# A change to a kernel

A Trainium2 kernel in raw Bass. Each change is traced through the code before it is run; then its result is given, and at the end why.

## The inputs

From the reference program:

~~~python
kernel_name = 'mk_dlrm_tower_d1_rec_r8_0c36bf'
~~~

The reference program's inputs, by name, type and shape:

~~~text
dense_ctx: float32 [2048, 16]
ids: int32 [2048, 16]
tbl_0: float32 [12500, 16]
tbl_1: float32 [1250, 16]
tbl_2: float32 [1000, 16]
tbl_3: float32 [1250, 16]
tbl_4: float32 [12500, 16]
tbl_5: float32 [125000, 16]
tbl_6: float32 [125000, 16]
tbl_7: float32 [125000, 16]
tbl_8: float32 [1250, 16]
tbl_9: float32 [1000, 16]
tbl_10: float32 [12500, 16]
tbl_11: float32 [1000, 16]
tbl_12: float32 [1250, 16]
tbl_13: float32 [12500, 16]
tbl_14: float32 [1250, 16]
tbl_15: float32 [1250, 16]
r_x0: float32 [2048, 39, 16]
W_top1: float32 [272, 512]
b_top1: float32 [512]
W_top2: float32 [512, 256]
b_top2: float32 [256]
W_top3: float32 [256, 1]
L0_rec_w: float32 [16, 16, 16]
L0_rec_alpha: float32 [624, 16]
L0_rec_hv: float32 [16, 16, 1]
~~~

## The kernel

This version passes the check below.

~~~python
from contextlib import ExitStack
import numpy as np
import concourse.bass as bass
from concourse import mybir
F32 = mybir.dt.float32
F32R = mybir.dt.float32r
F16 = mybir.dt.float16
BF16 = mybir.dt.bfloat16
I32 = mybir.dt.int32
ALU = mybir.AluOpType
ACT = mybir.ActivationFunctionType
AX_X = mybir.AxisListType.X
P = 128
VOCAB = [12500, 1250, 1000, 1250, 12500, 125000, 125000, 125000, 1250, 1000, 12500, 1000, 1250, 12500, 1250, 1250]
B, F, H, D, K = 2048, 39, 16, 16, 16
S = len(VOCAB)
E = S * D
REP = F
BLOCK = S * D
J = 8
ONE_HOT = [2, 9, 11, 1, 3, 8, 12]
ONE_HOT_LATE = ONE_HOT[:6]
GATHERED = [s for s in range(S) if s not in ONE_HOT_LATE]
RC = 125
CHUNKS = [VOCAB[s] // RC for s in ONE_HOT]
CHUNK0 = [sum(CHUNKS[:n]) for n in range(len(ONE_HOT))]
NCHUNK = sum(CHUNKS)
NCHUNK_LATE = sum(CHUNKS[:len(ONE_HOT_LATE)])
PARTS = 3
TILES = B // P
HALF = B // 2
HT = HALF // P
GB = 256
TPG = GB // P
SLOTS = 8
GROUPS = B // GB
STAGES = 3
HP = H // 2
F8 = -(-F // 8)
FM = 32
MC = J // 2
NC = MC + 1
EXW = MC * P + P
XLP = (NC + 1) // 2
N1, N2 = 512, 256
DC = 16
def first_value(f):
    return BLOCK * f // REP
def spread_runs():
    runs = []
    for lo, hi in ((0, FM), (FM, F)):
        for odd in (0, 1):
            fs = list(range(lo + odd, hi, 2))
            while fs:
                n = 1
                while n < len(fs) and first_value(fs[n]) == first_value(fs[0]) + 13 * n:
                    n += 1
                n -= n > 1 and first_value(fs[n - 1]) + J > E
                width = min(J, E - first_value(fs[0]))
                runs.append((fs[0], n, first_value(fs[0]), width))
                fs = fs[n:]
    return runs
RUNS = spread_runs()
NSMALL, NSMALL_LATE = len(ONE_HOT), len(ONE_HOT_LATE)
LOOKUPS = [(n, c) for n in range(NSMALL) for c in range(CHUNKS[n])]
SPLIT_FIRST = CHUNK0[3]
TAKE_AT = 5
SUM_AT, OPERANDS_AT, BLAST_AT, COEF_AT = 7, 10, 14, 17
DENSE_AT = 45
LATE_FIRST = 14
LATE_STEPS = 11
def late_lookups(step):
    if step < 0:
        return range(LATE_FIRST)
    if step >= LATE_STEPS:
        return range(0)
    return range(LATE_FIRST + (NCHUNK_LATE - LATE_FIRST) * step // LATE_STEPS,
                 LATE_FIRST + (NCHUNK_LATE - LATE_FIRST) * (step + 1) // LATE_STEPS)
def gathered_tables(g):
    return [s for s in GATHERED if g >= GROUPS // 2 or s not in ONE_HOT]
def gathered_by(g):
    return sum(16 * TPG * len(gathered_tables(n)) for n in range(g % 2, g + 1, 2))
def shape_constants():
    e = np.arange(F * BLOCK).reshape(F, D, D)
    first = np.array([first_value(f) for f in range(F)])[:, None, None, None]
    slot = (e[:, :, None, :] // REP) == first + np.arange(J)[None, None, :, None]
    slot_mask = np.zeros((F8 * 8, D, P), np.float32)
    slot_mask[0:F] = slot.reshape(F, D, P)
    slot_mask = slot_mask.reshape(F8, P, P).transpose(1, 0, 2).reshape(P, F8 * P)
    slot_block = (np.arange(P)[:, None] // D == np.arange(J)[None]).astype(np.float32)
    rows = np.arange(P)
    half = np.stack([rows // FM % 2 == 0, rows // FM % 2 == 1, rows // 64 == 0, rows // 64 == 1], 1)
    table_row = np.concatenate([np.arange(P)[:, None] * c + np.arange(c) for c in CHUNKS], 1)
    return slot_mask, np.concatenate([slot_block, half, table_row], 1).astype(np.float32)
def dlrm_tower(nc, ids, ids_t, small_tables, tables, x0_g, dense_t, alpha, w_hv, w1z, w1d, w2, b2, w3,
               slot_mask, masks, y):
    with ExitStack() as ctx:
        def sb(name, shape, dt=F32):
            return ctx.enter_context(nc.sbuf_tensor(name, shape, dt))
        def sem(name):
            return ctx.enter_context(nc.semaphore(name))
        ident = sb("ident", [P, P])
        ids_sb = sb("ids_sb", [P, TILES, S], I32)
        e_all = sb("e_all", [P, TILES * E])
        spread = sb("spread", [P, 2, TPG, EXW])
        xl = sb("xl", [P, 2, NC, GB])
        x0_main = sb("x0_main", [P, 2, HP, GB])
        x0_last = sb("x0_last", [P, 2, HP, GB])
        prod = sb("prod", [P, NC, HP, GB])
        coef = sb("coef", [P, NC, HP, 2 * K])
        z_sb = sb("z_sb", [P, 2, 2, GB])
        h1_sb = sb("h1_sb", [P, N1 // P, GB])
        h2_sb = sb("h2_sb", [P, N2 // P, GB])
        y_sb = sb("y_sb", [P, GROUPS, GB // 4])
        dense_sb = sb("dense_sb", [P, B], F32R)
        w1z_sb = sb("w1z_sb", [P, 2, N1])
        w1d_sb = sb("w1d_sb", [P, N1], F32R)
        w2_sb = sb("w2_sb", [P, N1 // P, N2])
        b2_sb = sb("b2_sb", [P, N2 // P])
        w3_sb = sb("w3_sb", [P, N2 // P])
        masks_sb = sb("masks_sb", [P, J + 4 + NCHUNK])
        block_sb, half_sb, row_sb = masks_sb[:, 0:J], masks_sb[:, J:J + 4], masks_sb[0:RC, J + 4:J + 4 + NCHUNK]
        parts = sb("parts", [RC, NCHUNK, PARTS, D], BF16)
        ids_h = sb("ids_h", [RC, NSMALL, B], F16)
        onehot = sb("onehot", [RC, SLOTS, HALF], BF16)
        alpha_sb = sb("alpha_sb", [P, F8, K])
        w_hv_sb = sb("w_hv_sb", [P, K * H + K])
        wh_sb = sb("wh_sb", [P, K, H])
        bsum_sb = sb("bsum_sb", [P, F + 1, K])
        arena = prod[:, :, :, :].rearrange("p c h b -> p (c h b)")
        at = [0]
        def early(n):
            at[0] += n
            assert at[0] <= NC * HP * GB
            return arena[:, at[0] - n:at[0]]
        mask_sb = early(F8 * P)
        alpha_block = early(F8 * 8 * K).rearrange("p (c f k) -> p c f k", c=F8, f=8)
        wblock = early(K * J * H).rearrange("p (k j h) -> p k j h", k=K, j=J)
        blast = early(K * 2 * 8 * J).rearrange("p (k h f j) -> p k h f j", k=K, h=2, j=J)
        table_sb = early(NCHUNK * D)[0:RC, :].rearrange("p (c d) -> p c d", d=D)
        rest_sb = early((NCHUNK - SPLIT_FIRST) * D)[0:RC, :].rearrange("p (c d) -> p c d", d=D)
        ids_i = early(STAGES * HALF)[0:RC, :].bitcast(I32).rearrange("p (a b) -> p a b", a=STAGES)
        dense_f = [spread[:, a, :, :].rearrange("p t c -> p (t c)")[:, 0:HALF] for a in range(2)]
        w1d_f = z_sb[:, 0, :, :].rearrange("p a b -> p (a b)")
        bank = [ctx.enter_context(nc.psum_tensor(f"bank{i}", [P, 512], F32)) for i in range(8)]
        z_ps = bank[0:2]
        t_ps = bank[2:4]
        h1_ps = bank[4:6]
        h2_ps = h1_ps[1]
        y_ps = h1_ps[0]
        look_ps = bank[6:8]
        b_ps, c_ps, c4_ps = bank[0:2], bank[2], bank[3]
        prep_in = sem("prep_in")
        masks_in = sem("masks_in")
        coef_in = sem("coef_in")
        table_in = sem("table_in")
        mlp_in = sem("mlp_in")
        pads_done = sem("pads_done")
        dense_in = sem("dense_in")
        dense_zeroed = sem("dense_zeroed")
        dense_high = sem("dense_high")
        dense_low = sem("dense_low")
        ident_done = sem("ident_done")
        ids_in = sem("ids_in")
        staged = [sem(f"staged{i}") for i in range(STAGES)]
        ids_ready = sem("ids_ready")
        wh_done = sem("wh_done")
        alpha_spread = sem("alpha_spread")
        bsum_done = sem("bsum_done")
        bsum_copied = sem("bsum_copied")
        lhs_done = sem("lhs_done")
        c_done = sem("c_done")
        coef_done = sem("coef_done")
        split_step = sem("split_step")
        onehot_ready = sem("onehot_ready")
        onehot_used = sem("onehot_used")
        looked_up = sem("looked_up")
        gathered = [sem(f"gathered{i}") for i in range(2)]
        x0_in = [sem(f"x0_in{i}") for i in range(2)]
        spread_ready = sem("spread_ready")
        transposed = sem("transposed")
        xl_ready = sem("xl_ready")
        product_ready = sem("product_ready")
        contracted = sem("contracted")
        z_ready = sem("z_ready")
        h1_summed = sem("h1_summed")
        h1_ready = sem("h1_ready")
        h2_summed = sem("h2_summed")
        h2_ready = sem("h2_ready")
        y_summed = sem("y_summed")
        y_ready = sem("y_ready")
        stored = sem("stored")
        PREP_LOADS, MLP_LOADS, X0_LOADS, DENSE_LOADS = 2, 4, 4, 12
        block = ctx.enter_context(nc.Block())
        @block.sync
        def _(sp):
            sp.dma_start(table_sb, small_tables.rearrange("p (c d) -> p c d", d=D)).then_inc(table_in, 16)
            sp.dma_start(masks_sb[:, :], masks).then_inc(masks_in, 16)
            sp.dma_start(alpha_sb[:, :, :], alpha.rearrange("(c p) k -> p c k", p=P)).then_inc(prep_in, 16)
            sp.dma_start(mask_sb, slot_mask).then_inc(prep_in, 16)
            sp.dma_start(w_hv_sb[:, :], w_hv.unsqueeze(0).broadcast_to([J, D, K * H + K])).then_inc(coef_in, 16)
            sp.wait_ge(dense_zeroed, 3)
            for q in range(4):
                rows = slice(32 * q, 32 * q + DC + 1)
                for a in range(2):
                    sp.dma_start(dense_f[a][rows, :], dense_t[:, a * HALF:(a + 1) * HALF]).then_inc(dense_in, 16)
                sp.dma_start(w1d_f[rows, :], w1d).then_inc(dense_in, 16)
            def load_x0(g, p):
                if g >= 2:
                    sp.wait_ge(product_ready, NC * (g - 1))
                mine = x0_g[g:g + 1]
                for j in range(2):
                    sp.dma_start(x0_main[64 * j:64 * j + 2 * FM, p, :, :],
                                 mine[0, :, 0:FM, :]).then_inc(x0_in[p], 16)
                for odd in range(2):
                    sp.dma_start(x0_last[64 * odd:64 * odd + 64, p, :, :],
                                 mine[0, odd, FM:FM + 8, :].unsqueeze(1).broadcast_to(
                                     [8, J, HP * GB])).then_inc(x0_in[p], 16)
            load_x0(0, 0)
            load_x0(1, 1)
            sp.dma_start(w1z_sb[:, :, :], w1z.rearrange("(a p) n -> p a n", p=P)).then_inc(mlp_in, 16)
            sp.dma_start(w2_sb[:, :, :], w2.rearrange("(a p) n -> p a n", p=P)).then_inc(mlp_in, 16)
            sp.dma_start(w3_sb[:, :], w3.rearrange("(a p) n -> p (a n)", p=P),
                         allow_slow_non_contiguous=True).then_inc(mlp_in, 16)
            for g in range(2, GROUPS):
                load_x0(g, g % 2)
            sp.wait_ge(y_ready, GROUPS)
            sp.dma_start(y.rearrange("(g q b) a -> q g (b a)", g=GROUPS, q=4), y_sb[0:97:32, :, :]).then_inc(stored, 16)
            sp.wait_ge(stored, 16)
        @block.gpsimd
        def _(pool):
            pool.dma_start(ids_sb[:, :, :], ids.rearrange("(t p) s -> p t s", p=P)).then_inc(ids_in, 16)
            pool.memset(ident[:, :], 0.0).then_inc(ident_done, 1)
            pool.wait_ge(ident_done, 1)
            pool.affine_select(out=ident[:, :], in_=ident[:, :], compare_op=ALU.not_equal, fill=1.0, base=0,
                               pattern=[[-1, P]], channel_multiplier=1).then_inc(ident_done, 1)
            pool.wait_ge(ids_in, 16)
            for g in range(GROUPS):
                if g >= 2:
                    pool.wait_ge(gathered[g % 2], gathered_by(g - 2))
                for t in range(g * TPG, (g + 1) * TPG):
                    for s in gathered_tables(g):
                        pool.indirect_dma_start(
                            out=e_all[:, t * E + s * D:t * E + (s + 1) * D], out_offset=None,
                            in_=tables[s], in_offset=bass.IndirectOffsetOnAxis(ap=ids_sb[:, t, s:s + 1], axis=0),
                        ).then_inc(gathered[g % 2], 16)
        @block.scalar
        def _(act):
            def stage_ids(i):
                n, a = i % NSMALL, i // NSMALL
                act.dma_start(ids_i[:, i % STAGES, :], ids_t[n:n + 1, a * HALF:(a + 1) * HALF].broadcast_to(
                    [RC, HALF])).then_inc(staged[i % STAGES], 16)
            def cast_ids(i):
                n, a = i % NSMALL, i // NSMALL
                act.wait_ge(staged[i % STAGES], 16 * (i // STAGES + 1))
                act.activation(ids_h[:, n, a * HALF:(a + 1) * HALF], ids_i[:, i % STAGES, :], ACT.Copy).then_inc(ids_ready, 1)
                if i + STAGES < NSMALL + NSMALL_LATE:
                    act.wait_ge(ids_ready, i + 1)
                    stage_ids(i + STAGES)
            for i in range(STAGES):
                stage_ids(i)
            act.dma_start(b2_sb[:, :], b2.rearrange("(a p) -> p a", p=P), allow_slow_non_contiguous=True).then_inc(mlp_in, 16)
            for i in range(NSMALL):
                cast_ids(i)
            act.wait_ge(dense_in, 16 * DENSE_LOADS)
            for a in range(2):
                act.activation(dense_sb[:, a * HALF:(a + 1) * HALF], dense_f[a], ACT.Copy).then_inc(dense_high, 1)
            act.activation(w1d_sb[:, :], w1d_f, ACT.Copy).then_inc(dense_high, 1)
            for i in range(NSMALL, NSMALL + NSMALL_LATE):
                cast_ids(i)
            def spread_group(g, p):
                act.wait_ge(gathered[p], gathered_by(g))
                act.wait_ge(looked_up, NSMALL if g < GROUPS // 2 else NSMALL + NSMALL_LATE)
                last = None
                for f0, count, i0, width in RUNS:
                    for odd in range(2):
                        src = window(g, i0, count, width)
                        if f0 < FM:
                            dst = spread[:, p, :, 0:MC * P].rearrange("p t (j h f) -> p t j h f", j=J, h=2)[
                                :, :, 0:width, odd, f0:f0 + 2 * count - 1:2]
                        else:
                            dst = spread[:, p, :, MC * P:EXW].rearrange("p t (h f j) -> p t h f j", h=2, f=8)[
                                :, :, odd, f0 - FM:f0 - FM + 2 * count - 1:2, 0:width].rearrange("p t f j -> p t j f")
                        last = act.activation(dst, src, ACT.Copy)
                last.then_inc(spread_ready, 1)
            def window(g, i0, count, width):
                first = e_all[:, g * TPG * E + i0:g * TPG * E + i0 + 1]
                return bass.AP(first.tensor, first.offset, [list(first.ap[0]), [E, TPG], [1, width], [13, count]])
            def copy_xl(g, p):
                for i in range(XLP):
                    act.wait_ge(transposed, XLP * g + (i + 1))
                    n = min(2, NC - 2 * i)
                    act.activation(xl[:, p, 2 * i:2 * i + n, :],
                                   t_ps[(p + i) % 2][:, 0:n * GB].rearrange("p (a b) -> p a b", a=n),
                                   ACT.Copy).then_inc(xl_ready, 1)
            def relu1(m):
                for i in range(2):
                    act.wait_ge(h1_summed, 2 * m + (i + 1))
                    act.activation(h1_sb[:, 2 * i:2 * i + 2, :],
                                   h1_ps[i][:, :].rearrange("p (a b) -> p a b", a=2), ACT.Relu).then_inc(h1_ready, 1)
            def relu2(m):
                act.wait_ge(h2_summed, m + 1)
                for a in range(2):
                    act.activation(h2_sb[:, a, :], h2_ps[:, a * GB:(a + 1) * GB], ACT.Relu,
                                   bias=b2_sb[:, a:a + 1]).then_inc(h2_ready, 1)
            def copy_y(m):
                act.wait_ge(y_summed, m + 1)
                act.activation(y_sb[:, m, :], y_ps[:, 0:GB // 4], ACT.Copy).then_inc(y_ready, 1)
            def copy_z(g, p):
                act.wait_ge(contracted, NC * (g + 1))
                act.activation(z_sb[:, p, :, :], z_ps[p][:, :].rearrange("p (a b) -> p a b", a=2),
                               ACT.Copy).then_inc(z_ready, 1)
            act.wait_ge(pads_done, 1)
            act.wait_ge(mlp_in, 16 * MLP_LOADS)
            spread_group(0, 0)
            copy_xl(0, 0)
            spread_group(1, 1)
            for g in range(GROUPS):
                p = g % 2
                if g < GROUPS - 1:
                    copy_xl(g + 1, 1 - p)
                if g > 0:
                    relu1(g - 1)
                if g < GROUPS - 2:
                    spread_group(g + 2, p)
                if g > 0:
                    relu2(g - 1)
                    copy_y(g - 1)
                copy_z(g, p)
            relu1(GROUPS - 1)
            relu2(GROUPS - 1)
            copy_y(GROUPS - 1)
        @block.vector
        def _(dve):
            for a in range(2):
                dve.memset(dense_f[a], 0.0).then_inc(dense_zeroed, 1)
            dve.memset(w1d_f, 0.0).then_inc(dense_zeroed, 1)
            def split_dense():
                dve.wait_ge(dense_high, 3)
                for a in range(2):
                    cols = slice(a * HALF, (a + 1) * HALF)
                    dve.tensor_tensor(dense_sb[64:P, cols], dense_f[a][64:P, :], dense_sb[64:P, cols],
                                      ALU.subtract).then_inc(dense_low, 1)
                for q in (32, 96):
                    dve.tensor_tensor(w1d_sb[q:q + 32, :], w1d_f[q:q + 32, :], w1d_sb[q:q + 32, :],
                                      ALU.subtract).then_inc(dense_low, 1)
                dve.wait_ge(dense_low, 4)
                pads = spread[:, :, :, MC * P:EXW].rearrange("p a t (h c) -> p (a t) h c", h=2)
                dve.memset(pads[:, :, :, (F - FM) * J - 1:64], 0.0).then_inc(pads_done, 1)
            def split_tables(part, chunks):
                rows = table_sb[:, chunks, :]
                rest = rest_sb[:, 0:chunks.stop - chunks.start, :]
                dve.tensor_copy(parts[:, chunks, 0, :], rows).then_inc(split_step, 1)
                dve.wait_ge(split_step, 4 * part + 1)
                dve.tensor_tensor(rest, rows, parts[:, chunks, 0, :], ALU.subtract).then_inc(split_step, 1)
                dve.wait_ge(split_step, 4 * part + 2)
                dve.tensor_copy(parts[:, chunks, 1, :], rest).then_inc(split_step, 1)
                dve.wait_ge(split_step, 4 * part + 3)
                dve.tensor_tensor(parts[:, chunks, 2, :], rest, parts[:, chunks, 1, :], ALU.subtract).then_inc(split_step, 1)
            def spread_alpha():
                dve.wait_ge(prep_in, 16 * PREP_LOADS)
                dve.tensor_tensor(alpha_block, alpha_sb[:, :, :].unsqueeze(2).broadcast_to([P, F8, 8, K]),
                                  block_sb.unsqueeze(1).unsqueeze(3).broadcast_to([P, F8, 8, K]),
                                  ALU.mult).then_inc(alpha_spread, 1)
            def coef_operands():
                dve.wait_ge(coef_in, 16)
                dve.tensor_tensor(wh_sb[:, :, :], w_hv_sb[:, 0:K * H].rearrange("p (k h) -> p k h", k=K),
                                  w_hv_sb[:, K * H:].unsqueeze(2).broadcast_to([P, K, H]), ALU.mult).then_inc(wh_done, 1)
                dve.wait_ge(wh_done, 1)
                dve.tensor_tensor(wblock, wh_sb[:, :, :].unsqueeze(2).broadcast_to([P, K, J, H]),
                                  block_sb.unsqueeze(1).unsqueeze(3).broadcast_to([P, K, J, H]),
                                  ALU.mult).then_inc(lhs_done, 1)
            def spread_sums():
                dve.wait_ge(bsum_done, 1)
                dve.tensor_copy(bsum_sb[:, 0:FM, :],
                                b_ps[0][:, :].rearrange("p (f k) -> p f k", k=K)).then_inc(bsum_copied, 1)
                dve.tensor_copy(bsum_sb[:, FM:FM + 8, :],
                                b_ps[1][:, 0:8 * K].rearrange("p (f k) -> p f k", k=K)).then_inc(bsum_copied, 1)
                dve.wait_ge(bsum_copied, 2)
                for h in range(2):
                    dve.tensor_tensor(
                        blast[:, :, h, :, :], bsum_sb[:, FM:FM + 8, :].rearrange("p f k -> p k f").unsqueeze(3).broadcast_to([P, K, 8, J]),
                        block_sb.unsqueeze(1).unsqueeze(2).broadcast_to([P, K, 8, J]), ALU.mult).then_inc(lhs_done, 1)
            def copy_coef():
                dve.wait_ge(c_done, 1)
                for h in range(2):
                    dve.tensor_scalar(
                        coef[:, 0:MC, :, h * K:(h + 1) * K].rearrange("p c a k -> p (c a) k"),
                        c_ps[:, :].rearrange("p (k c) -> p c k", k=K), half_sb[:, h:h + 1], None,
                        ALU.mult).then_inc(coef_done, 1)
                    dve.tensor_scalar(
                        coef[:, MC, :, h * K:(h + 1) * K],
                        c4_ps[:, 0:K * H].rearrange("p (k a h) -> p h a k", k=K, h=2)[:, h], half_sb[:, 2 + h:3 + h], None,
                        ALU.mult).then_inc(coef_done, 1)
            def make_onehot(a, i):
                n, c = LOOKUPS[i]
                at = a * NCHUNK + i
                if at >= SLOTS:
                    dve.wait_ge(onehot_used, at - SLOTS + 1)
                if c == 0:
                    dve.wait_ge(ids_ready, a * NSMALL + n + 1)
                dve.tensor_scalar(onehot[:, at % SLOTS, :], ids_h[:, n, a * HALF:(a + 1) * HALF],
                                  row_sb[:, i:i + 1], None, ALU.is_equal).then_inc(onehot_ready, 1)
            def take_rows(a, n):
                dve.wait_ge(onehot_used, a * NCHUNK + CHUNK0[n] + CHUNKS[n])
                s = ONE_HOT[n]
                dve.tensor_reduce(
                    e_all[:, :].rearrange("p (t i) -> p t i", i=E)[:, a * HT:(a + 1) * HT, s * D:(s + 1) * D],
                    look_ps[(a * NSMALL + n) % 2][:, 0:HT * PARTS * D].rearrange("p (t c d) -> p t d c", t=HT, c=PARTS),
                    AX_X, ALU.add).then_inc(looked_up, 1)
            def lookup_step(a, i):
                make_onehot(a, i)
                n, c = LOOKUPS[i]
                if n > 0 and c == TAKE_AT:
                    take_rows(a, n - 1)
            dve.wait_ge(table_in, 16)
            split_tables(0, slice(0, SPLIT_FIRST))
            dve.wait_ge(masks_in, 16)
            for i in range(NCHUNK):
                lookup_step(0, i)
                if i == 3:
                    dve.wait_ge(split_step, 4)
                    split_tables(1, slice(SPLIT_FIRST, NCHUNK))
                if i == SUM_AT:
                    spread_alpha()
                if i == OPERANDS_AT:
                    coef_operands()
                if i == BLAST_AT:
                    spread_sums()
                if i == DENSE_AT:
                    split_dense()
            take_rows(0, NSMALL - 1)
            copy_coef()
            for i in late_lookups(-1):
                lookup_step(1, i)
            for g in range(GROUPS):
                p = g % 2
                dve.wait_ge(x0_in[p], 16 * X0_LOADS * (g // 2 + 1))
                for c in range(NC):
                    dve.wait_ge(xl_ready, XLP * g + (c // 2 + 1))
                    if g > 0:
                        dve.wait_ge(contracted, NC * (g - 1) + (c + 1))
                    x0 = x0_main if c < MC else x0_last
                    dve.tensor_tensor(prod[:, c, :, :], x0[:, p, :, :],
                                      xl[:, p, c, :].unsqueeze(1).broadcast_to([P, HP, GB]),
                                      ALU.mult).then_inc(product_ready, 1)
                    if NC * g + c > 0:
                        for i in late_lookups(NC * g + c - 1):
                            lookup_step(1, i)
                    if NC * g + c == LATE_STEPS:
                        take_rows(1, NSMALL_LATE - 1)
        @block.tensor
        def _(pe):
            def sum_alpha():
                pe.wait_ge(prep_in, 16 * PREP_LOADS)
                pe.wait_ge(alpha_spread, 1)
                for c in range(F8):
                    last = pe.matmul(b_ps[c // 4][:, c % 4 * P:(c % 4 + 1) * P], mask_sb[:, c * P:(c + 1) * P],
                                     alpha_block[:, c, :, :].rearrange("p f k -> p (f k)"), start=True, stop=True)
                last.then_inc(bsum_done, 1)
            def make_coef(k):
                if k == 0:
                    pe.wait_ge(bsum_copied, 2)
                    pe.wait_ge(lhs_done, 3)
                for j in range(2):
                    for odd in range(2):
                        row = 64 * j + 32 * odd
                        pe.matmul(c_ps[row:row + FM, k * MC * HP:(k + 1) * MC * HP], bsum_sb[:, 0:FM, k],
                                  wblock[:, k, j::2, odd::2], start=True, stop=True)
                last = pe.matmul(c4_ps[:, k * H:(k + 1) * H], blast[:, k, :, :, :].rearrange("p h f j -> p (h f j)"),
                                 wh_sb[:, k, :], start=True, stop=True)
                if k == K - 1:
                    last.then_inc(c_done, 1)
            def look_up(a, i):
                n, c = LOOKUPS[i]
                at = a * NCHUNK + i
                turn = a * NSMALL + n
                if c == 0 and turn >= 2:
                    pe.wait_ge(looked_up, turn - 1)
                pe.wait_ge(onehot_ready, at + 1)
                for t in range(HT):
                    last = pe.matmul(look_ps[turn % 2][:, t * PARTS * D:(t + 1) * PARTS * D],
                                     onehot[:, at % SLOTS, t * P:(t + 1) * P],
                                     parts[:, i, :, :].rearrange("p c d -> p (c d)"),
                                     start=(c == 0 and t == 0), stop=(c == CHUNKS[n] - 1), skip_group_check=True)
                last.then_inc(onehot_used, 1)
            pe.wait_ge(split_step, 4)
            made = 0
            for i in range(NCHUNK):
                if i == SPLIT_FIRST:
                    pe.wait_ge(split_step, 8)
                look_up(0, i)
                if i == SUM_AT:
                    sum_alpha()
                while made < K and i >= COEF_AT + made * (NCHUNK - 1 - COEF_AT) // (K - 1):
                    make_coef(made)
                    made += 1
            def transpose_values(g, p):
                pe.wait_ge(spread_ready, g + 1)
                for i in range(XLP):
                    if g > 0 or i >= 2:
                        pe.wait_ge(xl_ready, XLP * g + (i - 1))
                    for c in range(2 * i, min(2 * i + 2, NC)):
                        for t in range(TPG):
                            col = c % 2 * GB + t * P
                            last = pe.transpose(t_ps[(p + i) % 2][:, col:col + P],
                                                spread[:, p, t, c * P:(c + 1) * P], ident[:, :])
                    last.then_inc(transposed, 1)
            def contract(g, p, c):
                pe.wait_ge(product_ready, NC * g + (c + 1))
                for a in range(2):
                    for q in range(4):
                        last = pe.matmul(z_ps[p][32 * q:32 * q + 32, a * GB:(a + 1) * GB], coef[:, c, 4 * a + q, :],
                                         prod[:, c, 4 * a + q, :], start=(c == 0 and a == 0), stop=(c == NC - 1),
                                         skip_group_check=True)
                last.then_inc(contracted, 1)
            def layer1(m, p, i):
                if m > 0 and i == 0:
                    pe.wait_ge(y_ready, m)
                for a in range(2):
                    out = h1_ps[i][:, a * GB:(a + 1) * GB]
                    cols = slice((2 * i + a) * P, (2 * i + a + 1) * P)
                    pe.matmul(out, w1d_sb[:, cols], dense_sb[:, m * GB:(m + 1) * GB], start=True, stop=False)
                    pe.matmul(out, w1z_sb[:, 0, cols], z_sb[:, p, 0, :], start=False, stop=False)
                    last = pe.matmul(out, w1z_sb[:, 1, cols], z_sb[:, p, 1, :], start=False, stop=True)
                last.then_inc(h1_summed, 1)
            def layer2(m):
                pe.wait_ge(h1_ready, 2 * m + 2)
                for a in range(2):
                    for c in range(N1 // P):
                        last = pe.matmul(h2_ps[:, a * GB:(a + 1) * GB], w2_sb[:, c, a * P:(a + 1) * P],
                                         h1_sb[:, c, :], start=(c == 0), stop=(c == N1 // P - 1))
                last.then_inc(h2_summed, 1)
            def layer3(m):
                pe.wait_ge(h2_ready, 2 * m + 2)
                for a in range(2):
                    for q in range(4):
                        last = pe.matmul(y_ps[32 * q:32 * q + 1, 0:GB // 4], w3_sb[:, a:a + 1],
                                         h2_sb[:, a, q * (GB // 4):(q + 1) * (GB // 4)], start=(a == 0), stop=(a == 1))
                last.then_inc(y_summed, 1)
            for i in late_lookups(-1):
                look_up(1, i)
            pe.wait_ge(ident_done, 2)
            pe.wait_ge(coef_done, 4)
            pe.wait_ge(mlp_in, 16 * (MLP_LOADS))
            pe.wait_ge(dense_low, 4)
            transpose_values(0, 0)
            for g in range(GROUPS):
                p = g % 2
                if g < GROUPS - 1:
                    transpose_values(g + 1, 1 - p)
                for c in range(NC):
                    contract(g, p, c)
                    if g > 0 and c == 0:
                        pe.wait_ge(z_ready, g)
                    if g > 0 and c < 2:
                        layer1(g - 1, 1 - p, c)
                    if g > 0 and c == 3:
                        layer2(g - 1)
                    for i in late_lookups(NC * g + c):
                        look_up(1, i)
                if g > 0:
                    layer3(g - 1)
            pe.wait_ge(z_ready, GROUPS)
            m, p = GROUPS - 1, (GROUPS - 1) % 2
            layer1(m, p, 0)
            layer1(m, p, 1)
            layer2(m)
            layer3(m)
def kernel(dense_ctx, ids, r_x0, W_top1, b_top1, W_top2, b_top2, W_top3, L0_rec_w, L0_rec_alpha, L0_rec_hv, **tables):
    import numpy as _np
    import concourse.bacc as _bacc
    from concourse import mybir as _mybir
    from concourse.bass_utils import run_bass_kernel_spmd as _run
    flat = lambda a: _np.ascontiguousarray(_np.asarray(a))
    ids, w1, hv = flat(ids), flat(W_top1), flat(L0_rec_hv)
    slot_mask, masks = shape_constants()
    x0 = _np.zeros((B, FM + 8, H), _np.float32)
    x0[:, 0:F] = flat(r_x0)
    arrays = {
        "ids": ids,
        "ids_t": flat(ids[:, ONE_HOT].T),
        **{f"tbl_{s}": flat(tables[f"tbl_{s}"]) for s in GATHERED},
        "x0_g": flat(x0.reshape(GROUPS, GB, FM + 8, HP, 2).transpose(0, 4, 2, 3, 1).reshape(GROUPS, 2, FM + 8, HP * GB)),
        "small_tables": _np.concatenate([flat(tables[f"tbl_{s}"]).reshape(RC, -1) for s in ONE_HOT], 1),
        "dense_t": _np.concatenate([flat(dense_ctx).T, _np.ones((1, B), _np.float32)], 0),
        "alpha": _np.concatenate([flat(L0_rec_alpha), _np.zeros(((8 * F8 - F) * S, K), _np.float32)], 0),
        "w_hv": _np.concatenate([flat(L0_rec_w).transpose(2, 0, 1).reshape(D, K * H), hv[:, :, 0].T], 1),
        "w1z": flat(w1[:K * H].reshape(K, H, N1).transpose(1, 0, 2).reshape(K * H, N1)),
        "w1d": _np.concatenate([w1[K * H:], flat(b_top1)[None]], 0),
        "w2": flat(W_top2),
        "b2": flat(b_top2),
        "w3": flat(W_top3),
        "slot_mask": slot_mask,
        "masks": masks,
    }
    nc = _bacc.Bacc("TRN2", target_bir_lowering=False, num_devices=1)
    aps = {n: nc.dram_tensor(n, a.shape, _mybir.dt.from_np(a.dtype), kind="ExternalInput").ap() for n, a in arrays.items()}
    table_aps = {s: aps.pop(f"tbl_{s}") for s in GATHERED}
    y = nc.dram_tensor("y", (B, 1), _mybir.dt.float32, kind="ExternalOutput").ap()
    dlrm_tower(nc, tables=table_aps, y=y, **aps)
    return _run(nc, [arrays], core_ids=[0]).results[0]["y"]
~~~

## The check

Each version is built for the chip and then run in the instruction-level simulator with its race detector on. The run must end, and the outputs must be finite and agree with the reference within bounds. A version can fail by a data race, a semaphore race, a deadlock, NaN or inf, wrong values, a read of memory that it has not written, or a refusal by the build. The simulator fills memory that was never written with NaN and refuses most reads of bytes that still belong to an earlier tile.

## Change 1, to the kernel above

~~~diff
--- before.py
+++ after.py
@@ -67,6 +67,10 @@
 TAKE_AT = 5
 SUM_AT, OPERANDS_AT, BLAST_AT, COEF_AT = 7, 10, 14, 17
 DENSE_AT = 45
+SPLIT_FROM = 2
+Z_LOW_AT, H1_LOW_AT = 1, (2, 3)
+LAYER1_AT, LAYER2_AT = (1, 2), 3
+TRANSPOSES_AT = 1
 LATE_FIRST = 14
 LATE_STEPS = 11
 def late_lookups(step):
@@ -121,7 +125,6 @@
         masks_sb = sb("masks_sb", [P, J + 4 + NCHUNK])
         block_sb, half_sb, row_sb = masks_sb[:, 0:J], masks_sb[:, J:J + 4], masks_sb[0:RC, J + 4:J + 4 + NCHUNK]
         parts = sb("parts", [RC, NCHUNK, PARTS, D], BF16)
-        ids_h = sb("ids_h", [RC, NSMALL, B], F16)
         onehot = sb("onehot", [RC, SLOTS, HALF], BF16)
         alpha_sb = sb("alpha_sb", [P, F8, K])
         w_hv_sb = sb("w_hv_sb", [P, K * H + K])
@@ -142,13 +145,22 @@
         ids_i = early(STAGES * HALF)[0:RC, :].bitcast(I32).rearrange("p (a b) -> p a b", a=STAGES)
         dense_f = [spread[:, a, :, :].rearrange("p t c -> p (t c)")[:, 0:HALF] for a in range(2)]
         w1d_f = z_sb[:, 0, :, :].rearrange("p a b -> p (a b)")
+        with nc.sbuf_tensor("ids_h", [RC, NSMALL, B], F16) as ids_h:
+            pass
+        splits = sb("splits", [P, NSMALL * B // 2], F32R)
+        w1z_parts = splits[:, 0:4 * N1].rearrange("p (i a n) -> p i a n", i=2, a=2)
+        w2_parts = splits[:, 4 * N1:8 * N1].rearrange("p (i a n) -> p i a n", i=2, a=N1 // P)
+        z_high, z_low = [splits[:, n * N1:(n + 1) * N1].rearrange("p (a b) -> p a b", a=2) for n in (8, 9)]
+        h1_high, h1_low = [splits[:, n * N1:(n + 2) * N1].rearrange("p (a b) -> p a b", a=N1 // P) for n in (10, 12)]
         bank = [ctx.enter_context(nc.psum_tensor(f"bank{i}", [P, 512], F32)) for i in range(8)]
         z_ps = bank[0:2]
         t_ps = bank[2:4]
         h1_ps = bank[4:6]
-        h2_ps = h1_ps[1]
-        y_ps = h1_ps[0]
         look_ps = bank[6:8]
+        def h2_ps(m):
+            return h1_ps[1] if m < SPLIT_FROM else look_ps[0]
+        def y_ps(m):
+            return h1_ps[0] if m < SPLIT_FROM else look_ps[1]
         b_ps, c_ps, c4_ps = bank[0:2], bank[2], bank[3]
         prep_in = sem("prep_in")
         masks_in = sem("masks_in")
@@ -183,6 +195,10 @@
         product_ready = sem("product_ready")
         contracted = sem("contracted")
         z_ready = sem("z_ready")
+        weights_high = sem("weights_high")
+        weights_low = sem("weights_low")
+        z_low_ready = sem("z_low_ready")
+        h1_low_ready = sem("h1_low_ready")
         h1_summed = sem("h1_summed")
         h1_ready = sem("h1_ready")
         h2_summed = sem("h2_summed")
@@ -296,20 +312,26 @@
             def relu1(m):
                 for i in range(2):
                     act.wait_ge(h1_summed, 2 * m + (i + 1))
-                    act.activation(h1_sb[:, 2 * i:2 * i + 2, :],
+                    out = h1_sb[:, :, :] if m < SPLIT_FROM else h1_high
+                    act.activation(out[:, 2 * i:2 * i + 2, :],
                                    h1_ps[i][:, :].rearrange("p (a b) -> p a b", a=2), ACT.Relu).then_inc(h1_ready, 1)
             def relu2(m):
                 act.wait_ge(h2_summed, m + 1)
                 for a in range(2):
-                    act.activation(h2_sb[:, a, :], h2_ps[:, a * GB:(a + 1) * GB], ACT.Relu,
+                    act.activation(h2_sb[:, a, :], h2_ps(m)[:, a * GB:(a + 1) * GB], ACT.Relu,
                                    bias=b2_sb[:, a:a + 1]).then_inc(h2_ready, 1)
             def copy_y(m):
                 act.wait_ge(y_summed, m + 1)
-                act.activation(y_sb[:, m, :], y_ps[:, 0:GB // 4], ACT.Copy).then_inc(y_ready, 1)
+                act.activation(y_sb[:, m, :], y_ps(m)[:, 0:GB // 4], ACT.Copy).then_inc(y_ready, 1)
             def copy_z(g, p):
                 act.wait_ge(contracted, NC * (g + 1))
-                act.activation(z_sb[:, p, :, :], z_ps[p][:, :].rearrange("p (a b) -> p a b", a=2),
+                out = z_sb[:, p, :, :] if g < SPLIT_FROM else z_high
+                act.activation(out, z_ps[p][:, :].rearrange("p (a b) -> p a b", a=2),
                                ACT.Copy).then_inc(z_ready, 1)
+            def round_weights():
+                act.wait_ge(onehot_ready, NCHUNK + NCHUNK_LATE)
+                act.activation(w1z_parts[:, 0, :, :], w1z_sb[:, :, :], ACT.Copy).then_inc(weights_high, 1)
+                act.activation(w2_parts[:, 0, :, :], w2_sb[:, :, :], ACT.Copy).then_inc(weights_high, 1)
             act.wait_ge(pads_done, 1)
             act.wait_ge(mlp_in, 16 * MLP_LOADS)
             spread_group(0, 0)
@@ -317,16 +339,18 @@
             spread_group(1, 1)
             for g in range(GROUPS):
                 p = g % 2
+                if g > 0:
+                    relu1(g - 1)
                 if g < GROUPS - 1:
                     copy_xl(g + 1, 1 - p)
                 if g > 0:
-                    relu1(g - 1)
+                    relu2(g - 1)
+                    copy_y(g - 1)
+                if g == SPLIT_FROM:
+                    round_weights()
+                copy_z(g, p)
                 if g < GROUPS - 2:
                     spread_group(g + 2, p)
-                if g > 0:
-                    relu2(g - 1)
-                    copy_y(g - 1)
-                copy_z(g, p)
             relu1(GROUPS - 1)
             relu2(GROUPS - 1)
             copy_y(GROUPS - 1)
@@ -413,6 +437,19 @@
                 n, c = LOOKUPS[i]
                 if n > 0 and c == TAKE_AT:
                     take_rows(a, n - 1)
+            def split_weights():
+                dve.wait_ge(weights_high, 2)
+                for parts_of, weights in ((w1z_parts, w1z_sb), (w2_parts, w2_sb)):
+                    dve.tensor_tensor(parts_of[:, 1, :, :], weights[:, :, :], parts_of[:, 0, :, :],
+                                      ALU.subtract).then_inc(weights_low, 1)
+            def make_z_low(m, p):
+                dve.wait_ge(z_ready, m + 1)
+                dve.tensor_tensor(z_low, z_ps[p][:, :].rearrange("p (a b) -> p a b", a=2), z_high,
+                                  ALU.subtract).then_inc(z_low_ready, 1)
+            def make_h1_low(m, i):
+                dve.wait_ge(h1_ready, 2 * m + (i + 1))
+                dve.scalar_tensor_tensor(h1_low[:, 2 * i:2 * i + 2, :], h1_ps[i][:, :].rearrange("p (a b) -> p a b", a=2), 0.0,
+                                         h1_high[:, 2 * i:2 * i + 2, :], ALU.max, ALU.subtract).then_inc(h1_low_ready, 1)
             dve.wait_ge(table_in, 16)
             split_tables(0, slice(0, SPLIT_FIRST))
             dve.wait_ge(masks_in, 16)
@@ -449,6 +486,17 @@
                             lookup_step(1, i)
                     if NC * g + c == LATE_STEPS:
                         take_rows(1, NSMALL_LATE - 1)
+                    if g == SPLIT_FROM + 1 and c == 0:
+                        split_weights()
+                    if g > SPLIT_FROM and c == Z_LOW_AT:
+                        make_z_low(g - 1, 1 - p)
+                    for i in range(2):
+                        if g > SPLIT_FROM and c == H1_LOW_AT[i]:
+                            make_h1_low(g - 1, i)
+            m, p = GROUPS - 1, (GROUPS - 1) % 2
+            make_z_low(m, p)
+            for i in range(2):
+                make_h1_low(m, i)
         @block.tensor
         def _(pe):
             def sum_alpha():
@@ -514,28 +562,51 @@
                                          prod[:, c, 4 * a + q, :], start=(c == 0 and a == 0), stop=(c == NC - 1),
                                          skip_group_check=True)
                 last.then_inc(contracted, 1)
+            def split_product(out, weights, k, cols, high, low, start, stop):
+                pe.matmul(out, weights[:, 0, k, cols], high, start=start, stop=False)
+                pe.matmul(out, weights[:, 1, k, cols], high, start=False, stop=False)
+                return pe.matmul(out, weights[:, 0, k, cols], low, start=False, stop=stop)
             def layer1(m, p, i):
-                if m > 0 and i == 0:
+                if 0 < m <= SPLIT_FROM and i == 0:
                     pe.wait_ge(y_ready, m)
+                if i == 0:
+                    pe.wait_ge(z_ready, m + 1)
+                    if m >= SPLIT_FROM:
+                        pe.wait_ge(weights_low, 2)
+                        pe.wait_ge(z_low_ready, m - SPLIT_FROM + 1)
                 for a in range(2):
                     out = h1_ps[i][:, a * GB:(a + 1) * GB]
                     cols = slice((2 * i + a) * P, (2 * i + a + 1) * P)
                     pe.matmul(out, w1d_sb[:, cols], dense_sb[:, m * GB:(m + 1) * GB], start=True, stop=False)
-                    pe.matmul(out, w1z_sb[:, 0, cols], z_sb[:, p, 0, :], start=False, stop=False)
-                    last = pe.matmul(out, w1z_sb[:, 1, cols], z_sb[:, p, 1, :], start=False, stop=True)
+                    for k in range(2):
+                        if m < SPLIT_FROM:
+                            last = pe.matmul(out, w1z_sb[:, k, cols], z_sb[:, p, k, :], start=False, stop=(k == 1))
+                        else:
+                            last = split_product(out, w1z_parts, k, cols, z_high[:, k, :], z_low[:, k, :],
+                                                 False, k == 1)
                 last.then_inc(h1_summed, 1)
             def layer2(m):
                 pe.wait_ge(h1_ready, 2 * m + 2)
+                if m == SPLIT_FROM:
+                    pe.wait_ge(looked_up, NSMALL + NSMALL_LATE)
+                if m >= SPLIT_FROM:
+                    pe.wait_ge(h1_low_ready, 2 * (m - SPLIT_FROM) + 2)
                 for a in range(2):
+                    out, cols = h2_ps(m)[:, a * GB:(a + 1) * GB], slice(a * P, (a + 1) * P)
                     for c in range(N1 // P):
-                        last = pe.matmul(h2_ps[:, a * GB:(a + 1) * GB], w2_sb[:, c, a * P:(a + 1) * P],
-                                         h1_sb[:, c, :], start=(c == 0), stop=(c == N1 // P - 1))
+                        if m < SPLIT_FROM:
+                            last = pe.matmul(out, w2_sb[:, c, cols], h1_sb[:, c, :], start=(c == 0), stop=(c == N1 // P - 1))
+                        else:
+                            last = split_product(out, w2_parts, c, cols, h1_high[:, c, :], h1_low[:, c, :],
+                                                 c == 0, c == N1 // P - 1)
                 last.then_inc(h2_summed, 1)
             def layer3(m):
                 pe.wait_ge(h2_ready, 2 * m + 2)
+                if m > SPLIT_FROM:
+                    pe.wait_ge(y_ready, m)
                 for a in range(2):
                     for q in range(4):
-                        last = pe.matmul(y_ps[32 * q:32 * q + 1, 0:GB // 4], w3_sb[:, a:a + 1],
+                        last = pe.matmul(y_ps(m)[32 * q:32 * q + 1, 0:GB // 4], w3_sb[:, a:a + 1],
                                          h2_sb[:, a, q * (GB // 4):(q + 1) * (GB // 4)], start=(a == 0), stop=(a == 1))
                 last.then_inc(y_summed, 1)
             for i in late_lookups(-1):
@@ -547,21 +618,19 @@
             transpose_values(0, 0)
             for g in range(GROUPS):
                 p = g % 2
-                if g < GROUPS - 1:
-                    transpose_values(g + 1, 1 - p)
                 for c in range(NC):
+                    if g < GROUPS - 1 and c == TRANSPOSES_AT:
+                        transpose_values(g + 1, 1 - p)
                     contract(g, p, c)
-                    if g > 0 and c == 0:
-                        pe.wait_ge(z_ready, g)
-                    if g > 0 and c < 2:
-                        layer1(g - 1, 1 - p, c)
-                    if g > 0 and c == 3:
+                    for i in range(2):
+                        if g > 0 and c == LAYER1_AT[i]:
+                            layer1(g - 1, 1 - p, i)
+                    if g > 0 and c == LAYER2_AT:
                         layer2(g - 1)
                     for i in late_lookups(NC * g + c):
                         look_up(1, i)
                 if g > 0:
                     layer3(g - 1)
-            pe.wait_ge(z_ready, GROUPS)
             m, p = GROUPS - 1, (GROUPS - 1) % 2
             layer1(m, p, 0)
             layer1(m, p, 1)
~~~

### Trace

1. Hunks in order.
- Constants: `SPLIT_FROM = 2`, `Z_LOW_AT, H1_LOW_AT`, `LAYER1_AT = (1, 2)`, `LAYER2_AT = 3`, `TRANSPOSES_AT = 1`.
- SBUF: `ids_h` is opened and closed; `splits` (F32R) follows with views for weight halves, z halves and h1 halves.
- PSUM: `h2_ps(m)`, `y_ps(m)` move to `look_ps` for m >= 2.
- Semaphores: `weights_high`, `weights_low`, `z_low_ready`, `h1_low_ready`.
- ACT: new destinations, `round_weights`; the loop is reordered to relu1, copy_xl, relu2, copy_y, round_weights, copy_z, spread_group.
- DVE: `split_weights`, `make_z_low`, `make_h1_low`, plus a tail.
- PE: `split_product`, moved waits, transposes at c == 1, layer1 at c == 1 and 2. The final `z_ready` wait moves into `layer1`.

2. Do the views fit? `ids_h` is 7 * 2048 * 2 = 28672 bytes per partition. `splits` is 7168 * 4 = 28672 bytes. The views use 4 + 4 + 1 + 1 + 2 + 2 = 14 blocks of 512, exactly 7168 elements. The shapes agree: 2*2*512 and 2*4*256 are both 2048, and h1 is 4*256 = 1024. Total SBUF does not grow.

3. Does reuse of the `ids_h` bytes race? Chunks are 8, 8, 8, 10, 10, 10, 10, so NCHUNK is 64 and NCHUNK_LATE is 54. The last reader is the 118th one-hot on DVE. `act.wait_ge(onehot_ready, NCHUNK + NCHUNK_LATE)` asks for 118 before the first write into `splits`. Earlier writers of `ids_h` are casts whose `ids_ready` counts DVE waited for. That closes the aliasing.

4. Can ACT stall for ever on that 118? Late step 10 runs on DVE after product index 11 (g = 2, c = 1), and on PE after contract index 10. DVE product 11 needs `xl_ready` 7 and `contracted` 7. Neither depends on `round_weights`, which ACT meets in its g = 2 iteration. No cycle arises there, provided that iteration is reached.

5. Are the new operands legal? `make_h1_low` has one PSUM tensor input and one SBUF tensor input; the Trainium skill's PSUM page allows a Vector instruction at most one tensor input from PSUM. `make_z_low` is the same. Matmul operands in `split_product` are F32R on both sides. The outputs of `make_z_low` and `make_h1_low` go to SBUF and hold 4-byte elements. Nothing here suggests a refusal.

6. PE removed `pe.wait_ge(z_ready, g)` at c == 0. Does contract(g, p, 0) overwrite an unread z bank? It needs copy_z(g-2), and `layer1(g - 2, ...)` in the preceding iteration waits `z_ready, m + 1` = g - 1. For m >= 2 it also waits `z_low_ready`, covering the DVE read. The order holds.

7. Now the ACT reorder against the PE reorder. ACT at iteration g runs `relu1(g - 1)` first, then `copy_xl(g + 1, 1 - p)`. PE at iteration g runs contract(g, 0), then at c == 1 `transpose_values(g + 1, 1 - p)`, contract(g, 1), layer1(g-1, 0), and at c == 2 layer1(g-1, 1). Does the transpose need something from the copy that now sits behind relu1?

8. Inside `transpose_values`, NC = 5 and XLP = (5 + 1)//2 = 3, so i runs 0, 1, 2. The wait is `pe.wait_ge(xl_ready, XLP * g + (i - 1))`, with two banks `t_ps[(p + i) % 2]` alternating. The third pair reuses the first pair's bank, so it waits for the first copy of the same group.

9. First trip, g = 0. Before the loop ACT runs spread_group(0), copy_xl(0), spread_group(1); `xl_ready` reaches 3 and `spread_ready` 2. PE does transpose_values(0): i = 2 waits 1, which copy_xl(0) supplies. In the loop, PE runs contract(0,0), then transpose_values(1,1), with waits 2, 3 and 4. ACT at g = 0 skips relu1 and goes to copy_xl(1,1), so 4 comes, then 5 and 6. ACT then does copy_z(0,0) once contracted is 5, giving z_ready 1, and spread_group(2,0), giving spread_ready 3. This trip finishes.

10. Second trip, g = 1. ACT starts with relu1(0): `act.wait_ge(h1_summed, 1)`. PE finishes contract(1,0) and its late lookups, then enters transpose_values(2,0). `spread_ready` 3 is met. i = 0 waits xl_ready 5, met; i = 1 waits 6, met. i = 2 waits 3*2 + 1 = 7. `xl_ready` is incremented only in `copy_xl`, so its value is 6. The seventh increment is the first activation of copy_xl(2,0), behind relu1(0) on ACT.

11. Does anything else raise `h1_summed` to 1? Only `last.then_inc(h1_summed, 1)` in `layer1`, and layer1(0, 0, 0) stands on PE after transpose_values(2,0) and contract(1,1). PE's wait is in its own instruction stream, so layer1 cannot pass it; the skill's tensor engine page grants only LDWEIGHTS pull-ahead, while matmuls stay in program order. ACT's queue is strict FIFO. So ACT waits for h1_summed 1 behind PE's wait for xl_ready 7, and PE waits for ACT. The cycle closes on every schedule.

12. Could DVE break it? DVE increments neither `xl_ready` nor `h1_summed`. At g = 1 it can complete its products on xl_ready 4 to 6, subject to contracted values. At g = 2 its first product needs xl_ready 7 and blocks too. The old ACT order, copy_xl(g+1) before relu1(g-1), supplied that seventh count first, so this cycle was absent.

13. Remaining places, briefly. Banks `look_ps` for h2 and y at m = 2 wait `looked_up, NSMALL + NSMALL_LATE` = 13, after all lookup reads. layer3 for m > 2 waits `y_ready, m`, and relu2(m-1) precedes copy_y(m-1) on ACT, so h2's bank is free by layer2 through `h1_ready` order. h1_ps for m >= 3 is guarded by layer2's `h1_low_ready` wait on the preceding group. All of this lies past g = 1.

14. Weighing: allocation, legality and aliasing show no fault, and the g = 0 trip has no new unordered access. The circular wait at g = 1, PE on xl_ready 7 and ACT on h1_summed 1, is certain and precedes every use of the split data. The forecast is a deadlock.

Verdict before the run: it deadlocks (chance of passing: 3 in 100).

### Result

The version deadlocked.

~~~text
DeadlockException: Deadlock detected!
simulate(): machine quiescent with 50 timeline(s) still parked — deadlock:
  core 0 I-1240: parked on SemWait { wait: SyncWait { sync_type: semaphore, id: 125, ant_name: Some("onehot_used"), wait_mode: sem_ge_imm, wait_value: Some(100), wait_reg: None }, receive_overhead_ns: 7 }
  core 0 I-2491: parked on SemWait { wait: SyncWait { sync_type: semaphore, id: 133, ant_name: Some("xl_ready"), wait_mode: sem_ge_imm, wait_value: Some(7), wait_reg: None }, receive_overhead_ns: 29 }
  core 0 I-3521: parked on SemWait { wait: SyncWait { sync_type: semaphore, id: 96, ant_name: Some("barrier_Pool_Activation_PE_DVE_SP_gather"), wait_mode: sem_ge_imm, wait_value: Some(4), wait_reg: None }, receive_overhead_ns: 8 }
[cut]
~~~

## Trying a fix

Steps 10 and 11 found it: `xl_ready` 7 is PE's wait in `transpose_values(2, 0)`; ACT's line is cut. `onehot_used` 100 is DVE's slot wait, one beyond PE's 99, so DVE stops earlier than step 12 says. Transposing after both `layer1` calls keeps ACT's new order.

~~~diff
--- before.py
+++ after.py
@@ -71,5 +71,5 @@
 Z_LOW_AT, H1_LOW_AT = 1, (2, 3)
 LAYER1_AT, LAYER2_AT = (1, 2), 3
-TRANSPOSES_AT = 1
+TRANSPOSES_AT = 3
 LATE_FIRST = 14
 LATE_STEPS = 11
~~~

At c == 3 both `layer1` halves are already issued, so `relu1` finishes and `copy_xl` can supply `xl_ready` 7; a value of 2 would still strand the second half. `layer2` follows the transposes, and the one-hots after c == 4 need the next group's first product, whose values are ready by then. The t_ps waits are unchanged. The remaining risk is the split path from group 2 on, which the deadlock hid; its counts and bank reuse agree on paper. Chance of passing: 88 in 100.

The patched version passed the check.

The run confirms that the circle is gone and that the split path from group 2 on passes; it was not run on a chip. The patch cures the fault by moving the transposes. It gives up their place at c == 1, so the contractions of c == 1 and 2 now precede them. Putting `copy_xl(g + 1, 1 - p)` back ahead of `relu1(g - 1)` on ACT was another place, at the cost of ACT's new order.

## Why change 1 failed

Two in-order streams that feed each other must take their shared jobs in compatible orders. The rule comes from the code's waits and from the order within each stream. Before the change ACT ran `copy_xl` ahead of `relu1`, and PE ran its transposes ahead of `layer1`. A chip would hang too: the skill pages give ACT a strict FIFO and let PE pull only LDWEIGHTS ahead.

The trace in hindsight. The forecast was right, and by the real cause. Step 10 decided it, with step 11 closing the circle.

Step 12 is false where it says of DVE "At g = 2 its first product needs xl_ready 7 and blocks too". DVE never reaches g = 2. It parks inside g = 1, after product index 9, on its one-hot slot wait. Its conclusion, that DVE cannot break the cycle, stands.

The patched version keeps the aliasing, operands and bank choices of steps 2 to 6 and 13, and its pass supports those closures in the simulator; chip behaviour there is not run.

To carry over. When work is reordered on two engines that feed each other, write both streams side by side for the iterations whose guards differ, beginning with the first that runs every moved job. Check that the producer of each awaited count does not stand behind a wait for something that the waiting engine issues only after its own wait.
